# A change to a kernel

A Trainium2 kernel in raw Bass. Each change is traced through the code before it is run; then its result is given, and at the end why.

## The inputs

From the reference program:

~~~python
kernel_name = 'mk_metaformer_d1_conv_nchw256_r4_e2d788'
_drawn_inputs = setup_inputs
def setup_inputs(seed: int=0):
    np.random.seed(seed)
    _w = jnp.asarray
    def _rec_inputs():
        import jax
        import jax.numpy as jnp
        _gk = jax.random.key(seed)
        x = -0.000125 + 0.9999 * jax.random.normal(jax.random.fold_in(_gk, 1), (32, 64, 16, 16), jnp.float32)
        return x
    x = _rec_inputs()
    def _L0_conv_setup():
        import jax, jax.numpy as jnp
        import numpy as np
        _E2M1_GRID = np.array([0.0, 0.5, 1.0, 1.5, 2.0, 3.0, 4.0, 6.0], dtype=np.float32)
        _E2M1_MIDS = np.array([0.25, 0.75, 1.25, 1.75, 2.5, 3.5, 5.0], dtype=np.float32)
        _BLOCK = 16
        def fake_quant_nvfp4(t):
            shape = t.shape
            v = t.reshape(-1, _BLOCK)
            amax = jnp.max(jnp.abs(v), axis=-1, keepdims=True)
            exp = jnp.ceil(jnp.log2(jnp.maximum(amax, jnp.float32(1e-30)) / 6.0))
            scale = jnp.where(amax > 0, jnp.exp2(exp), jnp.float32(1.0))
            u = v / scale
            a = jnp.abs(u)
            grid = jnp.asarray(_E2M1_GRID, dtype=t.dtype)
            mids = jnp.asarray(_E2M1_MIDS, dtype=t.dtype)
            idx = jnp.digitize(a, mids)
            q = jnp.sign(u) * grid[idx]
            return (q * scale).reshape(shape)
        key = jax.random.key(seed)
        kx, kw = jax.random.split(key)
        x = jax.random.normal(kx, (32, 64, 16, 16), dtype=jnp.float32)
        w = jax.random.normal(kw, (64, 64, 3, 3), dtype=jnp.float32) * 0.05
        return {'x': x, 'w': w}
    _L0_conv_all = _L0_conv_setup()
    _L0_conv_in = {k: v for k, v in _L0_conv_all.items() if k in ('w',)}
    del _L0_conv_all
    def _L0_ffn_setup():
        import jax, jax.numpy as jnp
        import numpy as np
        B, T, D, H, E = (16, 1024, 64, 128, 8)
        key = jax.random.key(seed)
        ks = jax.random.split(key, 5)
        x = jax.random.normal(ks[0], (B, T, D), dtype=jnp.float32)
        gate_w = jax.random.normal(ks[1], (D, E), dtype=jnp.float32) * 0.02
        gate_b = jnp.zeros((E,), dtype=jnp.float32)
        W1 = jax.random.normal(ks[2], (E, D, H), dtype=jnp.float32) * 0.02
        b1 = jnp.zeros((E, H), dtype=jnp.float32)
        W2 = jax.random.normal(ks[3], (E, H, D), dtype=jnp.float32) * 0.02
        b2 = jnp.zeros((E, D), dtype=jnp.float32)
        return {'x': x, 'gate_w': gate_w, 'gate_b': gate_b, 'W1': W1, 'b1': b1, 'W2': W2, 'b2': b2}
    _L0_ffn_all = _L0_ffn_setup()
    _L0_ffn_in = {k: v for k, v in _L0_ffn_all.items() if k in ('gate_w', 'gate_b', 'W1', 'b1', 'W2', 'b2')}
    del _L0_ffn_all
    return {'x': x, 'L0_conv_w': _L0_conv_in['w'], 'L0_ffn_gate_w': _L0_ffn_in['gate_w'], 'L0_ffn_gate_b': _L0_ffn_in['gate_b'], 'L0_ffn_W1': _L0_ffn_in['W1'], 'L0_ffn_b1': _L0_ffn_in['b1'], 'L0_ffn_W2': _L0_ffn_in['W2'], 'L0_ffn_b2': _L0_ffn_in['b2']}
def setup_inputs(seed=0):
    import zlib
    import numpy as np
    out = dict(_drawn_inputs(seed))
    spreads = {'L0_ffn_gate_b': (0.0, 0.666), 'L0_ffn_b1': (0.0, 0.8), 'L0_ffn_b2': (0.0, 0.592)}
    factors = {'L0_ffn_gate_w': 5.115, 'L0_ffn_W1': 8.0, 'L0_ffn_W2': 8.0}
    for name, (base, spread) in spreads.items():
        noise = np.random.default_rng([zlib.crc32(name.encode()), seed]).standard_normal(out[name].shape)
        drawn = base * np.exp(spread * noise) if base else spread * noise
        out[name] = jnp.asarray(drawn.astype(out[name].dtype))
    for name, factor in factors.items():
        out[name] = (out[name] * factor).astype(out[name].dtype)
    return out
~~~

## The kernel

This version passes the check below. Parts that the changes do not touch are left out, as marked.

~~~python
import concourse.bass as bass
from concourse import mybir
from contextlib import ExitStack
IMAGES, CH, SIDE = 32, 64, 16
PIX = SIDE * SIDE
EXPERTS, HIDDEN = 8, 128
TAPS = 9
PAIRS = IMAGES // 2
NCH = 8
COLS = PAIRS * PIX
W = COLS // NCH
TILES = W // 128
GROUPS = 2 * TILES
CTOK = GROUPS * 128
BLK = 16
PAD = SIDE + 2
HALF_IN = CH // 2
WBLK = HALF_IN * TAPS // BLK
# ... lines 19 to 21 left out
H_PAIR = [0, 1, 2, 0, 1, 2, 0, 1]
G2_LAG = 2
EXP_MASK = 0x7F800000
MANT_TOP = 0x00400000
SIGN_BIT = -0x80000000
ABS_MASK = 0x7FFFFFFF
MAGIC = 1.5 * 2.0 ** 22
ONE_BITS_2 = 0x7F000000
BELOW_4_3 = 1.33333325386047363281
AMAX_FLOOR = 1e-30
WSCALE = 2.0 ** 13
E2M1_MIDS = (5.0, 3.5, 2.5, 1.75, 1.25, 0.75, 0.25)
def program(nc, x, conv_w, gate_w, gate_b, W1, b1, W2, b2, out):
    fp32, fp16, bf16 = mybir.dt.float32, mybir.dt.float16, mybir.dt.bfloat16
    i32, u32 = mybir.dt.int32, mybir.dt.uint32
    ALU, ACT, AX = mybir.AluOpType, mybir.ActivationFunctionType, mybir.AxisListType
    ds = bass.ds
# ... lines 39 to 42 left out
    W2_d = W2.rearrange("e h d -> h e d")
    row_of = lambda v: v.rearrange("(a n) -> a n", a=1)
    ctx = ExitStack()
    with ctx:
        def sb(name, shape, dt=fp32):
            return ctx.enter_context(nc.sbuf_tensor(name, shape, dt))
        def sem(name):
            return ctx.enter_context(nc.semaphore(name))
        x_sb = sb("x_sb", [128, COLS])
        x2 = sb("x2", [128, COLS])
        work = sb("work", [128, COLS])
        p_sb = work[:, :].rearrange("p (k n) -> p k n", k=P_RING)
        xn = sb("xn", [128, COLS])
        qpad = sb("qpad", [128, PAIRS, PAD, PAD], bf16)
        hl = sb("hl", [128, NCH, GROUPS, 2, CH], fp16)
        xT = sb("xT", [128, NCH * CTOK], fp16)
# ... lines 59 to 66 stand in the diff
        lcur = sb("lcur", [128, GROUPS, EXPERTS])
        top = sb("top", [128, GROUPS, 8])
        topi = sb("topi", [128, GROUPS, 8], u32)
        esum = sb("esum", [128, GROUPS])
        rsum = sb("rsum", [128, GROUPS])
        sel1 = sb("sel1", [128, GROUPS, EXPERTS])
        sel2 = sb("sel2", [128, GROUPS, EXPERTS])
        sel = sb("sel", [128, GROUPS, EXPERTS])
        picked = sb("picked", [128, GROUPS, EXPERTS])
        gate = sb("gate", [128, EXPERTS, GROUPS])
        gateT = sb("gateT", [EXPERTS * GROUPS, 128])
        gate8 = sb("gate8", [128, CTOK])
        grow = sb("grow", [1, EXPERTS * CTOK])
        gbc = sb("gbc", [128, EXPERTS, CTOK])
        o_sb = sb("o_sb", [128, 2, W])
# ... lines 82 to 84 left out
        stack_id = sb("stack_id", [128, CH], bf16)
        iota_i = sb("iota_i", [128, GROUPS, EXPERTS], i32)
        iota_e = sb("iota_e", [128, GROUPS, EXPERTS])
        eps1 = sb("eps1", [128, 1])
        eps2 = sb("eps2", [128, 1])
        NW = EXPERTS * HIDDEN
        w_raw = sb("w_raw", [128, NW + EXPERTS])
        scratch = gbc[:, :, :].rearrange("p e n -> p (e n)")
        w_sc = scratch[:, 0:NW + EXPERTS]
        w_hi = sb("w_hi", [128, NW + EXPERTS], fp16)
        w_lo = sb("w_lo", [128, NW + EXPERTS], fp16)
# ... lines 96 to 99 left out
        w_back = sb("w_back", [128, EXPERTS + 1])
        w2_sb = sb("w2_sb", [128, EXPERTS, CH])
        b1_raw = sb("b1_raw", [EXPERTS, HIDDEN])
        b1_sb = sb("b1_sb", [128, EXPERTS])
        b2_sb = sb("b2_sb", [128, CH])
        gb_row = sb("gb_row", [1, EXPERTS])
        gb_sb = sb("gb_sb", [128, EXPERTS])
# ... lines 107 to 112 stand in the diff
        cw_scale = sb("cw_scale", [128, WBLK])
        cw_x = sb("cw_x", [128, TAPS, 2, 2, HALF_IN], bf16)
        cw_bd = sb("cw_bd", [128, TAPS, 2, CH], bf16)
        ps = ctx.enter_context(nc.psum_tensor("ps", [128, 8 * W], fp32))
        ACC, SPARE = 6, 7
        CWT = (NCH - 2) * W
        B1T = NCH * W - 128
        x_in = [sem(f"x_in{c}") for c in range(NCH)]
        w_in = sem("w_in")
        cw_in = sem("cw_in")
        w2_in = sem("w2_in")
        b_in = sem("b_in")
# ... lines 125 to 131 stand in the diff
        w_hi_ready = sem("w_hi_ready")
# ... lines 133 to 138 stand in the diff
        b1T_ready = sem("b1T_ready")
        b1_ready = sem("b1_ready")
        dve_link = sem("dve_link")
        cent1 = sem("cent1")
# ... lines 143 to 151 stand in the diff
        cent2 = sem("cent2")
# ... lines 153 to 158 stand in the diff
        hlT_ready = sem("hlT_ready")
        xT_ready = sem("xT_ready")
        logits_done = sem("logits_done")
        z_ready = sem("z_ready")
        exp_ready = sem("exp_ready")
        gate_ready = sem("gate_ready")
        gateT_done = sem("gateT_done")
        gateT_ready = sem("gateT_ready")
        gate8_zero = sem("gate8_zero")
# ... lines 168 to 178 left out
        def wait_alone(eng, *waits):
            held = []
            for k, (_, v) in enumerate(waits):
                if not isinstance(v, int):
# ... lines 183 to 188 left out
            for (s, _), v in zip(waits, held):
                eng.wait_ge(s, v)
        def bank(b, n=W):
            return ps[:, ds(b * W, n)]
        def by_group(ap):
            return ap.rearrange("p (g c) -> p g c", c=CH)
        @block.sync
        def _(sp):
            for c in range(NCH):
                sp.dma_start(x_sb[:, c * W:(c + 1) * W].rearrange("p (q n) -> p q n", n=PIX),
                             x_d[:, 2 * c:2 * c + 2, :]).then_inc(x_in[c], 16)
            def gate_rows(c):
                wait_alone(sp, (gateT_ready, c + 1))
                if not (isinstance(c, int) and c == 0):
                    wait_alone(sp, (gbc_ready, UNITS * c))
                sp.dma_start(grow[0:1, :], gateT[:, :]).then_inc(grow_in, 16)
                if not (isinstance(c, int) and c == 0):
                    wait_alone(sp, (g2_done, UNITS * (c - 1) + 1))
                sp.dma_start(gate8[0:EXPERTS, :], gateT[:, :]).then_inc(gate8_in, 16)
            def store(c, slot):
# ... lines 209 to 215 stand in the diff
                for s in range(2):
                    store(2 * i + s, s)
                    gate_rows(2 * i + s + 2)
            store(NCH - 2, 0)
            store(NCH - 1, 1)
            for s in range(2):
                sp.wait_ge(o_stored[s], 16 * (NCH // 2))
        @block.gpsimd
        def _(pool):
            count = [0]
            def link(ins):
                count[0] += 1
                ins.then_inc(pool_link, 1)
                pool.wait_ge(pool_link, count[0])
            pool.memset(center[:, :], 0.0)
            pool.memset(identf[:, :], 0.0)
            link(pool.memset(identh[:, :], 0.0))
            pool.memset(center[0:CH, 0:CH], -1.0 / CH)
            link(pool.memset(center[CH:128, CH:128], -1.0 / CH))
            diag = dict(compare_op=ALU.not_equal, base=0, pattern=[[-1, 128]], channel_multiplier=1)
            pool.affine_select(out=center[:, :], in_=center[:, :], fill=1.0 - 1.0 / CH, **diag).then_inc(const_ready, 1)
            pool.affine_select(out=identf[:, :], in_=identf[:, :], fill=1.0, **diag).then_inc(const_ready, 1)
            pool.affine_select(out=identh[:, :], in_=identh[:, :], fill=1.0, **diag).then_inc(const_ready, 1)
            link(pool.memset(stack_id[:, :], 0.0))
            link(pool.affine_select(out=stack_id[:, :], in_=stack_id[:, :], fill=1.0, compare_op=ALU.not_equal,
                                    base=0, pattern=[[-1, CH]], channel_multiplier=1))
            pool.affine_select(out=stack_id[:, :], in_=stack_id[:, :], fill=1.0, compare_op=ALU.not_equal,
                               base=-CH, pattern=[[-1, CH]], channel_multiplier=1).then_inc(const_ready, 1)
            pool.memset(eps1[:, :], LN1_EPS)
# ... lines 245 to 252 stand in the diff
                               w_raw[:, 0:NW].rearrange("p (e h) -> p e h", e=EXPERTS),
                               w_inv[:, 0:EXPERTS].unsqueeze(2).to_broadcast([128, EXPERTS, HIDDEN]), ALU.mult)
            pool.tensor_tensor(w_sc[:, NW:NW + EXPERTS], w_raw[:, NW:NW + EXPERTS],
                               w_inv[:, EXPERTS:EXPERTS + 1].to_broadcast([128, EXPERTS]), ALU.mult).then_inc(w_sc_ready, 1)
            pool.wait_ge(w_hi_ready, 1)
            pool.tensor_tensor(w_lo[:, :], w_sc[:, :], w_hi[:, :], ALU.subtract).then_inc(w_lo_ready, 1)
            pool.wait_ge(b_in, 64)
# ... lines 260 to 266 stand in the diff
                                   ALU.subtract).then_inc(q_ready, 1)
            with pool.Fori(0, NCH) as c:
                pool.wait_ge(xh_ready, c + 1)
                pool.tensor_tensor(hl[:, ds(c, 1), :, 1, :].rearrange("p z (r t) c -> p (z t) r c", r=2),
                                   xn[:, ds(c * W, W)].rearrange("p (t r c) -> p t r c", r=2, c=CH),
                                   hl[:, ds(c, 1), :, 0, :].rearrange("p z (r t) c -> p (z t) r c", r=2),
                                   ALU.subtract).then_inc(xl_ready, 1)
            def broadcast_gates(c):
                pool.wait_ge(grow_in, 16 * (c + 1))
                for e in range(EXPERTS):
                    if not (isinstance(c, int) and c == 0):
# ... lines 278 to 280 left out
            with pool.Fori(1, NCH) as c:
                broadcast_gates(c)
        @block.scalar
        def _(act):
            for half in range(2):
                act.dma_start(cw[half * CH:(half + 1) * CH, :], cw_d[half, :, :]).then_inc(cw_in, 16)
# ... lines 287 to 298 stand in the diff
            def deviation(c, summed, eps, ready):
                act.wait_ge(summed, c + 1)
# ... lines 301 to 306 stand in the diff
                deviation(c - 1, ss1, eps1, std1)
            deviation(NCH - 1, ss1, eps1, std1)
            act.wait_ge(w_sc_ready, 1)
            act.activation(w_hi[:, :], w_sc[:, :], ACT.Copy).then_inc(w_hi_ready, 1)
            act.wait_ge(b1T_ready, 1)
            act.activation(b1_sb[:, :], ps[:, B1T:B1T + EXPERTS], ACT.Copy).then_inc(b1_ready, 1)
            act.wait_ge(cwT_ready, 1)
            act.wait_ge(cwx_zero, 1)
            for r in range(2):
                lanes = slice(r * CH, (r + 1) * CH)
# ... lines 317 to 327 stand in the diff
                               xn[:, ds(c * W, W)].rearrange("p (t r c) -> p t r c", r=2, c=CH), ACT.Copy).then_inc(xh_ready, 1)
            def take_xT(c):
                act.wait_ge(hlT_ready, c + 1)
                act.activation(xT[:, ds(c * CTOK, CTOK)], ps[:, :].bitcast(fp16)[:, ds(c * CTOK, CTOK)], ACT.Copy).then_inc(xT_ready, 1)
# ... lines 332 to 346 stand in the diff
                if not (isinstance(c, int) and c == 0):
                    act.wait_ge(grow_in, 16 * c)
                    act.wait_ge(gate8_in, 16 * c)
                act.activation(gateT[:, :], ps[0:EXPERTS * GROUPS, SPARE * W:SPARE * W + 128], ACT.Copy).then_inc(gateT_ready, 1)
            def gelus(c, last=False):
                for u in range(UNITS):
# ... lines 353 to 361 stand in the diff
        @block.vector
        def _(dve):
            count = [0]
            base = [0]
            def link(ins, stand=False):
                count[0] += 1
                ins.then_inc(dve_link, 1)
                if stand:
                    wait_alone(dve, (dve_link, base[0] + count[0]))
                else:
                    dve.wait_ge(dve_link, base[0] + count[0])
            def loop(first, last, per, body):
                start = count[0]
                with dve.Fori(first, last) as c:
                    base[0], count[0] = (c - first) * per + start, 0
# ... lines 377 to 386 stand in the diff
            link(dve.tensor_reduce(cw_max[:, :], blocks(cw), AX.X, ALU.max, apply_absolute_value=True))
            link(dve.tensor_scalar(cw_max[:, :], cw_max[:, :], AMAX_FLOOR, BELOW_4_3, ALU.max, ALU.mult))
            link(dve.tensor_scalar(cw_pow[:, :].bitcast(i32), cw_max[:, :].bitcast(i32), EXP_MASK, None, ALU.bitwise_and))
            link(dve.tensor_scalar(cw_inv[:, :].bitcast(i32), cw_pow[:, :].bitcast(i32), -1.0, float(ONE_BITS_2), ALU.mult, ALU.add))
# ... lines 391 to 432 stand in the diff
            link(dve.tensor_scalar(w_inv[:, :].bitcast(i32), w_pow[:, :].bitcast(i32), -1.0, float(ONE_BITS_2), ALU.mult, ALU.add))
# ... lines 434 to 460 stand in the diff
                l = logit[:, ds(c, 1), :, :].rearrange("p z g e -> p (z g) e")
                link(dve.scalar_tensor_tensor(l, ps[:, ds(c * W, GROUPS * EXPERTS)].rearrange("p (g e) -> p g e", e=EXPERTS),
                                              w_back[:, EXPERTS:EXPERTS + 1],
                                              gb_sb[:, :].unsqueeze(1).to_broadcast([128, GROUPS, EXPERTS]), ALU.mult, ALU.add))
                m = lmax[:, ds(c, 1), :].rearrange("p z g -> p (z g)")
# ... lines 466 to 472 stand in the diff
                for g in groups:
                    last = dve.max(top[:, g, :], lcur[:, g, :])
                link(last, stand=True)
            def route_index(groups):
# ... lines 477 to 492 stand in the diff
                                  wide_e(rsum[:, :].unsqueeze(2)), ALU.mult).then_inc(gate_ready, 1)
            def weigh(c, u):
                n = UNITS * c + u
                dve.wait_ge(gelu_done, n + 1)
                dve.wait_ge(gbc_ready, n + 1)
                if not (isinstance(n, int) and n < P_RING):
                    dve.wait_ge(g2_done, n - P_RING + 1)
                dve.tensor_tensor(p_sb[:, u % P_RING, :], bank(2 * H_PAIR[u], 2 * W), gbc[:, u, :],
                                  ALU.mult).then_inc(p_ready, 1)
            def finish(c, slot, stored):
                dve.wait_ge(g2_done, UNITS * (c + 1))
                if stored is not None:
                    dve.wait_ge(o_stored[slot], stored)
                dve.tensor_tensor(o_sb[:, slot, :], bank(ACC), x2[:, ds(c * W, W)], ALU.add).then_inc(o_ready, 1)
            def ffn(c, slot_before, stored, route=True, first=False):
                for u in range(UNITS):
# ... lines 509 to 527 stand in the diff
            start = count[0]
            with dve.Fori(1, (NCH - 2) // 2) as i:
                base[0], count[0] = (i - 1) * (2 * PER) + start, 0
                for s in range(2):
                    ffn(2 * i + 1 + s, s, 16 * i)
                assert count[0] == 2 * PER, count[0]
            base[0], count[0] = 0, start + 2 * PER * ((NCH - 2) // 2 - 1)
            ffn(NCH - 1, 0, 16 * (NCH // 2 - 1), route=False)
            finish(NCH - 1, 1, 16 * (NCH // 2 - 1))
        @block.tensor
        def _(pe):
            pe.wait_ge(const_ready, 5)
            def center_chunk(c, src, done):
                for t in range(TILES):
                    col = c * W + t * 128
                    last = pe.matmul(ps[:, col:col + 128], src[:, col:col + 128], center[:, :], start=True, stop=True)
                last.then_inc(done, 1)
# ... lines 545 to 547 left out
            for c in range(NCH):
                if c == NCH - 2:
                    pe.wait_ge(xn1_ready, NCH)
                    pe.wait_ge(cwx_ready, 1)
                    for k in range(TAPS):
                        last = pe.matmul(ps[:, CWT + k * CH:CWT + (k + 1) * CH],
                                         cw_x[:, k, :, :, :].rearrange("p a b c -> p (a b c)"), stack_id[:, :],
                                         start=True, stop=True)
                    last.then_inc(cwT_ready, 1)
                    pe.wait_ge(b_in, 64)
                    pe.transpose(ps[:, B1T:B1T + EXPERTS], b1_raw[:, :], identf[0:EXPERTS, 0:EXPERTS]).then_inc(b1T_ready, 1)
                    pe.wait_ge(cwbd_ready, 2)
                    pe.wait_ge(b1_ready, 1)
                pe.wait_ge(xn1_ready, c + 1)
                for t in range(TILES):
                    col = c * W + t * 128
                    last = pe.transpose(ps[:, col:col + 128], xn[:, col:col + 128], identf[:, :])
                last.then_inc(xnT_ready, 1)
            with pe.Fori(0, NCH) as c:
                pe.wait_ge(q_ready, c + 1)
                for k in range(TAPS):
                    last = pe.matmul(bank(c), cw_bd[:, k, :, :].rearrange("p r o -> p (r o)"),
                                     qpad[:, ds(2 * c, 2), k // 3:k // 3 + SIDE, k % 3:k % 3 + SIDE],
                                     start=(k == 0), stop=(k == TAPS - 1))
                last.then_inc(conv_done, 1)
            for c in range(NCH):
                pe.wait_ge(x2_ready, c + 1)
                center_chunk(c, x2, cent2)
            def transpose_halves(c):
                pe.wait_ge(xl_ready, c + 1)
                for g in range(GROUPS):
                    col = c * CTOK + g * 128
                    last = pe.transpose(ps[:, :].bitcast(fp16)[:, col:col + 128],
                                        hl[:, c, g, :, :].rearrange("p z c -> p (z c)"), identh[:, :])
                last.then_inc(hlT_ready, 1)
            def logits(c):
                pe.wait_ge(xT_ready, c + 1)
                for g in range(GROUPS):
                    for wgt in (w_hi, w_lo):
                        last = pe.matmul(ps[:, c * W + g * EXPERTS:c * W + (g + 1) * EXPERTS],
                                         xT[:, c * CTOK + g * 128:c * CTOK + (g + 1) * 128], wgt[:, NW:NW + EXPERTS],
                                         start=(wgt is w_hi), stop=(wgt is w_lo))
                last.then_inc(logits_done, 1)
            pe.wait_ge(w_lo_ready, 1)
            for c in range(NCH):
                transpose_halves(c)
                if c >= 2:
                    logits(c - 2)
            logits(NCH - 2)
            logits(NCH - 1)
# ... lines 598 to 603 stand in the diff
                             gate[:, :, :].rearrange("p e g -> p (e g)"), identf[:, :]).then_inc(gateT_done, 1)
            def first_product(c, u):
                if isinstance(c, int) and c == 0:
                    if u < 3:
                        pe.wait_ge(z_ready, 2 * (u + 1))
                    else:
                        pe.wait_ge(p_ready, u - 2)
# ... lines 611 to 614 left out
                for w_half in (w_hi, w_lo):
                    for r in range(2):
                        last = pe.matmul(bank(2 * H_PAIR[u] + r), w_half[:, u * HIDDEN:(u + 1) * HIDDEN],
                                         xT[:, ds(c * CTOK + r * W, W)], start=(w_half is w_hi), stop=(w_half is w_lo))
                last.then_inc(g1_done, 1)
            def second_product(c, u):
                if u == 0:
# ... lines 622 to 627 stand in the diff
                pe.wait_ge(p_ready, UNITS * c + u + 1)
                for r in range(2):
                    last = pe.matmul(ps[r * CH:(r + 1) * CH, ACC * W:(ACC + 1) * W], w2_sb[:, u, :],
                                     p_sb[:, u % P_RING, r * W:(r + 1) * W], start=False, stop=(u == UNITS - 1))
                last.then_inc(g2_done, 1)
# ... lines 633 to 646 stand in the diff
            ffn(NCH - 1, route=False)
            for u in range(UNITS - G2_LAG, UNITS):
                second_product(NCH - 1, u)
def kernel(x, L0_conv_w, L0_ffn_gate_w, L0_ffn_gate_b, L0_ffn_W1, L0_ffn_b1, L0_ffn_W2, L0_ffn_b2):
    import numpy as np
    import concourse.bacc as bacc
    from concourse import mybir as mb
    from concourse.bass_utils import run_bass_kernel_spmd
    nc = bacc.Bacc("TRN2", target_bir_lowering=False, num_devices=1)
    given = dict(x=x, conv_w=L0_conv_w, gate_w=L0_ffn_gate_w, gate_b=L0_ffn_gate_b,
                 W1=L0_ffn_W1, b1=L0_ffn_b1, W2=L0_ffn_W2, b2=L0_ffn_b2)
# ... lines 658 to 664 left out
~~~

## The check

Each version is built for the chip and then run in the instruction-level simulator with its race detector on. The run must end, and the outputs must be finite and agree with the reference within bounds. A version can fail by a data race, a semaphore race, a deadlock, NaN or inf, wrong values, a read of memory that it has not written, or a refusal by the build. The simulator fills memory that was never written with NaN and refuses most reads of bytes that still belong to an earlier tile.

## Change 1, to the kernel above

~~~diff
--- before.py
+++ after.py
@@ -59,8 +59,6 @@
         ssum = sb("ssum", [128, NCH, GROUPS])
         std = sb("std", [128, NCH, GROUPS])
         rstd = sb("rstd", [128, NCH, GROUPS])
-        amax = sb("amax", [128, W // BLK])
-        bscale = sb("bscale", [128, W // BLK])
         logit = sb("logit", [128, NCH, GROUPS, EXPERTS])
         lmax = sb("lmax", [128, NCH, GROUPS])
         ex = sb("ex", [128, NCH, GROUPS, EXPERTS])
@@ -107,6 +105,10 @@
         cw = sb("cw", [128, HALF_IN * TAPS])
         CWN = HALF_IN * TAPS
         cw_u, cw_a, cw_n, cw_m = (scratch[:, 2 * NW + k * CWN:2 * NW + (k + 1) * CWN] for k in range(4))
+        cw_steps = scratch[:, 2 * NW + 4 * CWN:2 * NW + 11 * CWN].rearrange("p (k n) -> p k n", k=7)
+        BLKS = W // BLK
+        amax, bscale = (scratch[:, (6 + k) * NW:(6 + k) * NW + NCH * BLKS].rearrange("p (c b) -> p c b", c=NCH)
+                        for k in range(2))
         cw_max = sb("cw_max", [128, WBLK])
         cw_pow = sb("cw_pow", [128, WBLK])
         cw_inv = sb("cw_inv", [128, WBLK])
@@ -125,7 +127,7 @@
         const_ready = sem("const_ready")
         pool_link = sem("pool_link")
         border_zero = sem("border_zero")
-        waits_amax = sem("w_amax_ready")
+        w_amax_ready = sem("w_amax_ready")
         w_gmax_ready = sem("w_gmax_ready")
         w_inv_ready = sem("w_inv_ready")
         w_sc_ready = sem("w_sc_ready")
@@ -133,6 +135,8 @@
         w_lo_ready = sem("w_lo_ready")
         gb_ready = sem("gb_ready")
         cwx_zero = sem("cwx_zero")
+        cw_abs_ready = sem("cw_abs_ready")
+        cw_level_ready = sem("cw_level_ready")
         cwx_ready = sem("cwx_ready")
         cwT_ready = sem("cwT_ready")
         cwbd_ready = sem("cwbd_ready")
@@ -143,9 +147,15 @@
         sq1 = sem("sq1")
         ss1 = sem("ss1")
         std1 = sem("std1")
+        rstd1 = sem("rstd1")
         xn1_ready = sem("xn1_ready")
         xnT_ready = sem("xnT_ready")
+        block_max = sem("block_max")
+        block_bound = sem("block_bound")
+        block_magic = sem("block_magic")
+        exponent_ready = sem("exponent_ready")
         magic_ready = sem("magic_ready")
+        biased_ready = sem("biased_ready")
         q_ready = sem("q_ready")
         conv_done = sem("conv_done")
         x2_ready = sem("x2_ready")
@@ -153,6 +163,7 @@
         sq2 = sem("sq2")
         ss2 = sem("ss2")
         std2 = sem("std2")
+        rstd2 = sem("rstd2")
         xn2_ready = sem("xn2_ready")
         xh_ready = sem("xh_ready")
         xl_ready = sem("xl_ready")
@@ -209,7 +220,11 @@
                 wait_alone(sp, (o_ready, c + 1))
                 sp.dma_start(out_d[:, ds(2 * c, 2), :],
                              o_sb[:, slot, :].rearrange("p (q n) -> p q n", n=PIX)).then_inc(o_stored[slot], 16)
-            sp.wait_ge(gate8_zero, 1)
+            sp.dma_start(b1_raw[:, :], b1).then_inc(b_in, 16)
+            sp.dma_start(gb_row[0:1, :], row_of(gate_b)).then_inc(b_in, 16)
+            sp.dma_start(w2_sb[:, :, :], W2_d).then_inc(b_in, 16)
+            sp.wait_ge(gate8_zero, 2)
+            sp.dma_start(b2_sb[0:EXPERTS, :], b2).then_inc(b_in, 16)
             gate_rows(0)
             gate_rows(1)
             with sp.Fori(0, (NCH - 2) // 2) as i:
@@ -245,8 +260,18 @@
             pool.memset(eps2[:, :], LN2_EPS)
             link(pool.iota(iota_i[:, :, :], pattern=[[0, GROUPS], [1, EXPERTS]], base=0, channel_multiplier=0))
             pool.tensor_copy(iota_e[:, :, :], iota_i[:, :, :]).then_inc(const_ready, 1)
-            pool.wait_ge(waits_amax, 1)
+            pool.memset(cw_bd[:, :, :, :].rearrange("p a b c -> p (a b c)").bitcast(fp32), 0.0)
+            pool.memset(cw_x[:, :, :, :, :].rearrange("p a b c d -> p (a b c d)").bitcast(fp32), 0.0).then_inc(cwx_zero, 1)
+            pool.wait_ge(cw_abs_ready, 1)
+            for k, (mid, step) in enumerate(zip(E2M1_MIDS, (4.0, 2.0, 2.0, 1.0, 1.0, 1.0, 1.0))):
+                last = pool.tensor_scalar(cw_steps[:, k, :], cw_a[:, :], mid, step, ALU.is_ge, ALU.mult)
+            link(last)
+            pool.wait_ge(w_amax_ready, 1)
             pool.partition_all_reduce(w_gmax[:, :], w_amax[:, :], 128, bass.bass_isa.ReduceOp.max).then_inc(w_gmax_ready, 1)
+            link(pool.tensor_tensor(cw_steps[:, 0:3, :], cw_steps[:, 0:3, :], cw_steps[:, 3:6, :], ALU.add))
+            link(pool.tensor_tensor(cw_steps[:, 0, :], cw_steps[:, 0, :], cw_steps[:, 1, :], ALU.add))
+            link(pool.tensor_tensor(cw_steps[:, 2, :], cw_steps[:, 2, :], cw_steps[:, 6, :], ALU.add))
+            pool.tensor_tensor(cw_m[:, :], cw_steps[:, 0, :], cw_steps[:, 2, :], ALU.add).then_inc(cw_level_ready, 1)
             pool.memset(qpad[:, :, :, :].rearrange("p a b c -> p (a b c)").bitcast(fp32), 0.0).then_inc(border_zero, 1)
             pool.wait_ge(w_inv_ready, 1)
             pool.tensor_tensor(w_sc[:, 0:NW].rearrange("p (e h) -> p e h", e=EXPERTS),
@@ -260,7 +285,7 @@
             pool.partition_broadcast(gb_sb[:, :], gb_row[0:1, :], 128).then_inc(gb_ready, 1)
             pool.wait_ge(border_zero, 1)
             with pool.Fori(0, NCH) as c:
-                pool.wait_ge(magic_ready, c + 1)
+                pool.wait_ge(biased_ready, c + 1)
                 pool.tensor_tensor(qpad[:, ds(2 * c, 2), 1:SIDE + 1, 1:SIDE + 1],
                                    work[:, ds(c * W, W)].rearrange("p (q h w) -> p q h w", q=2, h=SIDE),
                                    xn[:, ds(c * W, W)].rearrange("p (q h w) -> p q h w", q=2, h=SIDE),
@@ -287,12 +312,8 @@
             for half in range(2):
                 act.dma_start(w_raw[half * CH:(half + 1) * CH, 0:NW].rearrange("p (e h) -> p e h", e=EXPERTS),
                               W1_d).then_inc(w_in, 16)
+            for half in range(2):
                 act.dma_start(w_raw[half * CH:(half + 1) * CH, NW:NW + EXPERTS], gate_w).then_inc(w_in, 16)
-            act.dma_start(b1_raw[:, :], b1).then_inc(b_in, 16)
-            act.dma_start(gb_row[0:1, :], row_of(gate_b)).then_inc(b_in, 16)
-            act.wait_ge(gate8_zero, 2)
-            act.dma_start(b2_sb[0:EXPERTS, :], b2).then_inc(b_in, 16)
-            act.dma_start(w2_sb[:, :, :], W2_d).then_inc(b_in, 16)
             def square(c, centered, squared):
                 act.wait_ge(centered, c + 1)
                 act.activation(work[:, ds(c * W, W)], bank(c), ACT.Square).then_inc(squared, 1)
@@ -301,6 +322,7 @@
                 act.activation(std[:, ds(c, 1), :], ssum[:, ds(c, 1), :], ACT.Sqrt, bias=eps[:, 0:1],
                                scale=1.0 / CH).then_inc(ready, 1)
             act.wait_ge(const_ready, 5)
+            act.activation(std[:, 0, 0:1], eps1[:, 0:1], ACT.Sqrt)
             square(0, cent1, sq1)
             with act.Fori(1, NCH) as c:
                 square(c, cent1, sq1)
@@ -317,11 +339,6 @@
                 last = act.activation(cw_bd[lanes, :, r, :],
                                       ps[lanes, CWT:CWT + TAPS * CH].rearrange("p (k o) -> p k o", k=TAPS), ACT.Copy)
                 last.then_inc(cwbd_ready, 1)
-            square(0, cent2, sq2)
-            with act.Fori(1, NCH) as c:
-                square(c, cent2, sq2)
-                deviation(c - 1, ss2, eps2, std2)
-            deviation(NCH - 1, ss2, eps2, std2)
             def high_half(c):
                 act.wait_ge(xn2_ready, c + 1)
                 act.activation(hl[:, ds(c, 1), :, 0, :].rearrange("p z (r t) c -> p (z t) r c", r=2),
@@ -332,15 +349,18 @@
             def exponential(c):
                 act.wait_ge(z_ready, c + 1)
                 act.activation(ex[:, ds(c, 1), :, :], ex[:, ds(c, 1), :, :], ACT.Exp).then_inc(exp_ready, 1)
-            high_half(0)
-            high_half(1)
-            high_half(2)
-            with act.Fori(3, NCH) as c:
-                high_half(c)
-                take_xT(c - 3)
-            for c in range(NCH - 3, NCH):
-                take_xT(c)
-            with act.Fori(0, NCH) as c:
+            for step in range(NCH + 6):
+                if step < NCH:
+                    square(step, cent2, sq2)
+                if 0 <= step - 1 < NCH:
+                    deviation(step - 1, ss2, eps2, std2)
+                if 0 <= step - 3 < NCH:
+                    high_half(step - 3)
+                if 0 <= step - 5 < NCH:
+                    take_xT(step - 5)
+                if step >= NCH + 2:
+                    exponential(step - NCH - 2)
+            for c in range(4, NCH):
                 exponential(c)
             def take_gateT(c):
                 act.wait_ge(gateT_done, c + 1)
@@ -353,9 +373,10 @@
                     act.wait_ge(g1_done, UNITS * c + u + 1)
                     h = bank(2 * H_PAIR[u], 2 * W)
                     act.activation(h, h, ACT.Gelu, bias=b1_sb[:, u:u + 1], scale=w_back[:, u:u + 1]).then_inc(gelu_done, 1)
-                    if u == 5 and not last:
+                    if u == 6 and not last:
                         take_gateT(c + 1)
             take_gateT(0)
+            act.activation(std[:, 0, 0:1], eps1[:, 0:1], ACT.Gelu)
             with act.Fori(0, NCH - 1) as c:
                 gelus(c)
             gelus(NCH - 1, last=True)
@@ -377,10 +398,6 @@
                     body(c)
                     assert count[0] == per, count[0]
                 base[0], count[0] = 0, start + per * (last - first)
-            dve.memset(cw_x[:, :, :, :, :].rearrange("p a b c d -> p (a b c d)").bitcast(fp32), 0.0)
-            dve.memset(cw_bd[:, :, :, :].rearrange("p a b c -> p (a b c)").bitcast(fp32), 0.0).then_inc(cwx_zero, 1)
-            dve.memset(gate8[:, :], 0.0).then_inc(gate8_zero, 1)
-            dve.memset(b2_sb[:, :], 0.0).then_inc(gate8_zero, 1)
             dve.wait_ge(cw_in, 32)
             blocks = lambda t: t[:, :].rearrange("p (b k) -> p b k", k=BLK)
             wide = lambda t: t[:, :].unsqueeze(2).to_broadcast([128, WBLK, BLK])
@@ -391,42 +408,41 @@
             dve.tensor_scalar(cw_scale[:, :], cw_pow[:, :], 0.125, None, ALU.mult)
             link(dve.tensor_scalar(cw_inv[:, :], cw_inv[:, :], 4.0, None, ALU.mult))
             link(dve.tensor_tensor(blocks(cw_u), blocks(cw), wide(cw_inv), ALU.mult))
-            link(dve.tensor_scalar(cw_a[:, :].bitcast(i32), cw_u[:, :].bitcast(i32), ABS_MASK, None, ALU.bitwise_and))
-            link(dve.tensor_scalar(cw_n[:, :], cw_a[:, :], E2M1_MIDS[0], 2.0, ALU.is_ge, ALU.mult))
-            link(dve.scalar_tensor_tensor(cw_m[:, :], cw_a[:, :], E2M1_MIDS[1], cw_n[:, :], ALU.is_ge, ALU.add))
-            link(dve.scalar_tensor_tensor(cw_n[:, :], cw_a[:, :], E2M1_MIDS[2], cw_m[:, :], ALU.is_ge, ALU.add))
-            link(dve.tensor_scalar(cw_m[:, :], cw_n[:, :], 2.0, None, ALU.mult))
-            src, dst = cw_m, cw_n
-            for mid in E2M1_MIDS[3:]:
-                link(dve.scalar_tensor_tensor(dst[:, :], cw_a[:, :], mid, src[:, :], ALU.is_ge, ALU.add))
-                src, dst = dst, src
+            dve.tensor_scalar(cw_a[:, :].bitcast(i32), cw_u[:, :].bitcast(i32), ABS_MASK, None,
+                              ALU.bitwise_and).then_inc(cw_abs_ready, 1)
             dve.tensor_scalar(cw_u[:, :].bitcast(i32), cw_u[:, :].bitcast(i32), SIGN_BIT, None, ALU.bitwise_and)
-            link(dve.tensor_scalar(blocks(cw_a), blocks(src), 1.0, None, ALU.mult))
-            link(dve.tensor_tensor(blocks(dst), blocks(cw_a), wide(cw_scale), ALU.mult))
-            link(dve.tensor_tensor(cw_a[:, :].bitcast(i32), dst[:, :].bitcast(i32), cw_u[:, :].bitcast(i32), ALU.bitwise_or))
-            for half in range(2):
-                lanes = slice(half * CH, (half + 1) * CH)
-                for r in range(2):
-                    last = dve.tensor_copy(cw_x[lanes, :, r, half, :],
-                                           cw_a[lanes, :].rearrange("p (i k) -> p k i", k=TAPS))
-            last.then_inc(cwx_ready, 1)
             dve.wait_ge(w_in, 64)
             dve.tensor_reduce(w_amax[:, 0:EXPERTS], w_raw[:, 0:NW].rearrange("p (e h) -> p e h", e=EXPERTS), AX.X,
                               ALU.max, apply_absolute_value=True)
             dve.tensor_reduce(w_amax[:, EXPERTS:EXPERTS + 1], w_raw[:, NW:NW + EXPERTS], AX.X,
-                              ALU.max, apply_absolute_value=True).then_inc(waits_amax, 1)
+                              ALU.max, apply_absolute_value=True).then_inc(w_amax_ready, 1)
+            dve.memset(gate8[:, :], 0.0).then_inc(gate8_zero, 1)
+            dve.memset(b2_sb[:, :], 0.0).then_inc(gate8_zero, 1)
             def wide_groups(t, c):
                 return t[:, ds(c, 1), :].rearrange("p z g -> p (z g)").unsqueeze(2).to_broadcast([128, GROUPS, CH])
             def reduce_squares(c, squared, summed):
                 dve.wait_ge(squared, c + 1)
                 dve.tensor_reduce(ssum[:, ds(c, 1), :].rearrange("p z g -> p (z g)"),
                                   by_group(work[:, ds(c * W, W)]), AX.X, ALU.add).then_inc(summed, 1)
-            def normalise(c, deviations, ready):
+            def invert(c, deviations, inverted):
                 dve.wait_ge(deviations, c + 1)
-                link(dve.reciprocal(rstd[:, ds(c, 1), :], std[:, ds(c, 1), :]))
+                dve.reciprocal(rstd[:, ds(c, 1), :], std[:, ds(c, 1), :]).then_inc(inverted, 1)
+            def normalise(c, inverted, ready):
+                dve.wait_ge(inverted, c + 1)
                 dve.tensor_tensor(by_group(xn[:, ds(c * W, W)]), by_group(bank(c)), wide_groups(rstd, c),
                                   ALU.mult).then_inc(ready, 1)
-            loop(0, NCH, 0, lambda c: reduce_squares(c, sq1, ss1))
+            def layernorm(squared, summed, deviations, inverted, ready):
+                reduce_squares(0, squared, summed)
+                reduce_squares(1, squared, summed)
+                invert(0, deviations, inverted)
+                with dve.Fori(2, NCH) as c:
+                    normalise(c - 2, inverted, ready)
+                    reduce_squares(c, squared, summed)
+                    invert(c - 1, deviations, inverted)
+                normalise(NCH - 2, inverted, ready)
+                invert(NCH - 1, deviations, inverted)
+                normalise(NCH - 1, inverted, ready)
+            layernorm(sq1, ss1, std1, rstd1, xn1_ready)
             dve.wait_ge(w_gmax_ready, 1)
             link(dve.tensor_scalar(w_gmax[:, :], w_gmax[:, :], AMAX_FLOOR, None, ALU.max))
             link(dve.tensor_scalar(w_pow[:, :].bitcast(i32), w_gmax[:, :].bitcast(i32), EXP_MASK, None, ALU.bitwise_and))
@@ -434,27 +450,64 @@
             dve.tensor_scalar(w_back[:, :], w_pow[:, :], 1.0 / WSCALE, None, ALU.mult)
             link(dve.tensor_scalar(w_inv[:, :], w_inv[:, :], WSCALE, None, ALU.mult))
             dve.engine_nop().then_inc(w_inv_ready, 1)
-            loop(0, NCH, 1, lambda c: normalise(c, std1, xn1_ready))
-            def magic(c):
+            dve.wait_ge(cw_level_ready, 1)
+            link(dve.tensor_tensor(blocks(cw_a), blocks(cw_m), wide(cw_scale), ALU.mult))
+            link(dve.tensor_tensor(cw_n[:, :].bitcast(i32), cw_a[:, :].bitcast(i32), cw_u[:, :].bitcast(i32), ALU.bitwise_or))
+            dve.wait_ge(cwx_zero, 1)
+            for half in range(2):
+                lanes = slice(half * CH, (half + 1) * CH)
+                for r in range(2):
+                    last = dve.tensor_copy(cw_x[lanes, :, r, half, :],
+                                           cw_n[lanes, :].rearrange("p (i k) -> p k i", k=TAPS))
+            last.then_inc(cwx_ready, 1)
+            blk = lambda a: a.rearrange("p (b k) -> p b k", k=BLK)
+            def block_maxima(c):
                 dve.wait_ge(xnT_ready, c + 1)
-                blk = lambda a: a.rearrange("p (b k) -> p b k", k=BLK)
-                cols = ds(c * W, W)
-                m = xn[:, cols]
-                link(dve.tensor_reduce(amax[:, :], blk(bank(c)), AX.X, ALU.max, apply_absolute_value=True))
-                link(dve.tensor_scalar(amax[:, :], amax[:, :], AMAX_FLOOR, BELOW_4_3 * 2.0 ** 20, ALU.max, ALU.mult))
-                link(dve.tensor_scalar(bscale[:, :].bitcast(i32), amax[:, :].bitcast(i32), EXP_MASK, MANT_TOP,
-                                       ALU.bitwise_and, ALU.bitwise_or))
-                link(dve.tensor_scalar(m.bitcast(i32), bank(c).bitcast(i32), EXP_MASK, None, ALU.bitwise_and))
-                link(dve.scalar_tensor_tensor(blk(m), blk(m), MAGIC, bscale[:, :].unsqueeze(2).to_broadcast([128, W // BLK, BLK]),
-                                              ALU.mult, ALU.max))
-                dve.tensor_tensor(work[:, cols], bank(c), m, ALU.add).then_inc(magic_ready, 1)
-            loop(0, NCH, 5, magic)
+                dve.tensor_reduce(amax[:, ds(c, 1), :].rearrange("p z b -> p (z b)"), blk(bank(c)), AX.X, ALU.max, apply_absolute_value=True).then_inc(block_max, 1)
+            def exponents(c):
+                dve.tensor_scalar(xn[:, ds(c * W, W)].bitcast(i32), bank(c).bitcast(i32), EXP_MASK, None,
+                                  ALU.bitwise_and).then_inc(exponent_ready, 1)
+            def block_bounds(c):
+                dve.wait_ge(block_max, c + 1)
+                dve.tensor_scalar(amax[:, ds(c, 1), :], amax[:, ds(c, 1), :], AMAX_FLOOR, BELOW_4_3 * 2.0 ** 20,
+                                  ALU.max, ALU.mult).then_inc(block_bound, 1)
+            def block_magics(c):
+                dve.wait_ge(block_bound, c + 1)
+                dve.tensor_scalar(bscale[:, ds(c, 1), :].bitcast(i32), amax[:, ds(c, 1), :].bitcast(i32), EXP_MASK, MANT_TOP,
+                                  ALU.bitwise_and, ALU.bitwise_or).then_inc(block_magic, 1)
+            def magics(c):
+                dve.wait_ge(block_magic, c + 1)
+                dve.wait_ge(exponent_ready, c + 1)
+                m = blk(xn[:, ds(c * W, W)])
+                dve.scalar_tensor_tensor(m, m, MAGIC, bscale[:, ds(c, 1), :].rearrange("p z b -> p (z b)").unsqueeze(2).to_broadcast([128, BLKS, BLK]),
+                                         ALU.mult, ALU.max).then_inc(magic_ready, 1)
+            def bias(c):
+                dve.wait_ge(magic_ready, c + 1)
+                dve.tensor_tensor(work[:, ds(c * W, W)], bank(c), xn[:, ds(c * W, W)], ALU.add).then_inc(biased_ready, 1)
+            block_maxima(0)
+            exponents(0)
+            block_bounds(0)
+            block_magics(0)
+            block_maxima(1)
+            magics(0)
+            exponents(1)
+            with dve.Fori(1, NCH - 1) as c:
+                block_bounds(c)
+                bias(c - 1)
+                block_magics(c)
+                block_maxima(c + 1)
+                magics(c)
+                exponents(c + 1)
+            block_bounds(NCH - 1)
+            bias(NCH - 2)
+            block_magics(NCH - 1)
+            magics(NCH - 1)
+            bias(NCH - 1)
             def residual(c):
                 dve.wait_ge(conv_done, c + 1)
                 dve.tensor_tensor(x2[:, ds(c * W, W)], bank(c), x_sb[:, ds(c * W, W)], ALU.add).then_inc(x2_ready, 1)
             loop(0, NCH, 0, residual)
-            loop(0, NCH, 0, lambda c: reduce_squares(c, sq2, ss2))
-            loop(0, NCH, 1, lambda c: normalise(c, std2, xn2_ready))
+            layernorm(sq2, ss2, std2, rstd2, xn2_ready)
             dve.wait_ge(gb_ready, 1)
             def shifted_logits(c):
                 dve.wait_ge(logits_done, c + 1)
@@ -466,7 +519,8 @@
                 link(dve.tensor_reduce(m, l, AX.X, ALU.max))
                 dve.tensor_tensor(ex[:, ds(c, 1), :, :].rearrange("p z g e -> p (z g) e"), l,
                                   m.unsqueeze(2).to_broadcast([128, GROUPS, EXPERTS]), ALU.subtract).then_inc(z_ready, 1)
-            loop(0, NCH, 2, shifted_logits)
+            for c in range(3):
+                shifted_logits(c)
             def route_copy(c):
                 link(dve.tensor_copy(lcur[:, :, :], logit[:, ds(c, 1), :, :].rearrange("p z g e -> p (z g) e")), stand=True)
             def route_max(groups):
@@ -477,16 +531,19 @@
                 for g in groups:
                     last = dve.max_index(topi[:, g, :], top[:, g, :], lcur[:, g, :])
                 link(last)
-            def route_gates(c):
-                e = ex[:, ds(c, 1), :, :].rearrange("p z g e -> p (z g) e")
-                wide_e = lambda a: a.to_broadcast([128, GROUPS, EXPERTS])
+            wide_e = lambda a: a.to_broadcast([128, GROUPS, EXPERTS])
+            def ex_of(c):
+                return ex[:, ds(c, 1), :, :].rearrange("p z g e -> p (z g) e")
+            def route_sum(c):
                 dve.wait_ge(exp_ready, c + 1)
-                dve.tensor_reduce(esum[:, :], e, AX.X, ALU.add)
+                dve.tensor_reduce(esum[:, :], ex_of(c), AX.X, ALU.add)
+            def route_select():
                 dve.tensor_tensor(sel1[:, :, :], iota_e[:, :, :], wide_e(topi[:, :, 0:1]), ALU.is_equal)
                 link(dve.tensor_tensor(sel2[:, :, :], iota_e[:, :, :], wide_e(topi[:, :, 1:2]), ALU.is_equal))
+            def route_gates(c):
                 dve.reciprocal(rsum[:, :], esum[:, :])
                 link(dve.tensor_tensor(sel[:, :, :], sel1[:, :, :], sel2[:, :, :], ALU.add))
-                link(dve.tensor_tensor(picked[:, :, :], e, sel[:, :, :], ALU.mult))
+                link(dve.tensor_tensor(picked[:, :, :], ex_of(c), sel[:, :, :], ALU.mult))
                 if not (isinstance(c, int) and c == 0):
                     dve.wait_ge(gateT_done, c)
                 dve.tensor_tensor(gate[:, :, :].rearrange("p e g -> p g e"), picked[:, :, :],
@@ -509,19 +566,30 @@
                     weigh(c, u)
                     if u == G2_LAG - 1 and not first:
                         finish(c - 1, slot_before, stored)
-                    if route:
-                        if u == 0:
-                            route_copy(c + 1)
-                            route_max(range(GROUPS))
-                        if u == 2:
-                            route_index(range(GROUPS))
-                        if u == 3:
-                            route_gates(c + 1)
+                    if route and u == 0:
+                        route_copy(c + 1)
+                        route_sum(c + 1)
+                    if route and u == 1:
+                        route_max(range(GROUPS // 2))
+                    if route and u == 2:
+                        route_max(range(GROUPS // 2, GROUPS))
+                    if route and u == 3:
+                        route_index(range(GROUPS))
+                    if route and u == 4:
+                        route_select()
+                    if route and u == 5:
+                        route_gates(c + 1)
             route_copy(0)
             route_max(range(GROUPS))
+            shifted_logits(3)
             route_index(range(GROUPS))
+            shifted_logits(4)
+            route_sum(0)
+            route_select()
             route_gates(0)
-            PER = 6
+            for c in range(5, NCH):
+                shifted_logits(c)
+            PER = 7
             ffn(0, None, None, first=True)
             ffn(1, 0, None)
             ffn(2, 1, None)
@@ -598,6 +666,7 @@
             def transpose_gates(c):
                 if isinstance(c, int) and c == 0:
                     pe.wait_ge(gate_ready, 1)
+                    pe.wait_ge(z_ready, NCH)
                 else:
                     wait_alone(pe, (gate_ready, c + 1), (gateT_ready, c))
                 pe.transpose(ps[0:EXPERTS * GROUPS, SPARE * W:SPARE * W + 128],
@@ -622,6 +691,8 @@
                     pe.wait_ge(gate8_in, 16 * (c + 1))
                     if not (isinstance(c, int) and c == 0):
                         pe.wait_ge(o_ready, c)
+                    if isinstance(c, int) and c == 0:
+                        pe.wait_ge(z_ready, ACC + 1)
                     for r in range(2):
                         pe.matmul(ps[r * CH:(r + 1) * CH, ACC * W:(ACC + 1) * W], b2_sb[:, :], gate8[:, r * W:(r + 1) * W],
                                   start=True, stop=False)
@@ -633,14 +704,14 @@
             def ffn(c, route=True, first=False):
                 for u in range(UNITS):
                     first_product(c, u)
+                    if first and u == 0:
+                        transpose_gates(0)
                     if u >= G2_LAG:
                         second_product(c, u - G2_LAG)
                     elif not first:
                         second_product(c - 1, u - G2_LAG + UNITS)
-                    if u == 5 and route:
+                    if u == 6 and route:
                         transpose_gates(c + 1)
-            pe.wait_ge(z_ready, NCH)
-            transpose_gates(0)
             ffn(0, first=True)
             with pe.Fori(1, NCH - 1) as c:
                 ffn(c)
~~~

### Trace

1. Hunks in order.
   - `amax` and `bscale` move from own tensors to `[128, 8, 32]` views of `scratch` (the bytes of `gbc`); `cw_steps` is a new view there.
   - `waits_amax` becomes `w_amax_ready`; new semaphores `cw_abs_ready`, `cw_level_ready`, `rstd1/2`, `block_max`, `block_bound`, `block_magic`, `exponent_ready`, `biased_ready`.
   - The small loads (`b1_raw`, `gb_row`, `w2_sb`, `b2_sb`) move from the Scalar queue to sync.
   - Pool takes the zeroing of `cw_bd`, `cw_x` and the weight levels; its quantiser loop waits on `biased_ready`.
   - Scalar: dummy Sqrt and Gelu into `std`, a `range(NCH + 6)` interleaving, `take_gateT` at u=6.
   - Vector: pipelined layernorm and quantiser, routing split over u=0..5, `PER` = 7.
   - Tensor: `transpose_gates(0)` inside the first `ffn`, new `z_ready` waits.

2. Scratch layout. `W` = 512, `NW` = 1024, `CWN` = 288. `w_sc` takes 0..1032, the four `cw_*` 2048..3200, `cw_steps` 3200..5216, `amax` 6144..6400, `bscale` 7168..7424, in 8192 columns. Nothing overlaps. Can `broadcast_gates(0)` write `gbc` too early? It waits `grow_in` 16, which follows `gateT_ready`, `gateT_done` and `gate_ready`, all after the quantiser on Vector. That chain orders it.

3. Weight levels. Old doubled weights for mids 5, 3.5, 2.5 and the rest were 4, 2, 2, 1, 1, 1, 1; the new steps match. Sums: 0..2 += 3..5, 0 += 1, 2 += 6, then 0 + 2: all seven planes, each once. Every dependent Pool add has a `link`. `cw_a` is reused by Vector only after `cw_level_ready`, which is behind every Pool reader. Is `cw_u` overwritten while `cw_a` is made from it? Both are same-shape Vector operations in one FIFO with no wait between them; the later one likely touches each element after the earlier has read it, and reads no output of it. The later read of `cw_u` comes after a linked wait on a younger Vector instruction.

4. Zeroing. `cwx_zero` is now incremented once, by the `cw_x` memset, which follows the `cw_bd` memset on Pool. Each Q7 core runs its share in order, so completion of the second on all eight cores implies the first. Vector waits `cwx_zero` before `cw_x`; Scalar's existing `act.wait_ge(cwx_zero, 1)` guards `cw_bd`.

5. Loads. `b_in` still receives four times 16 and its printed waits are for 64. `sp.wait_ge(gate8_zero, 2)` precedes both the `b2_sb` load and the first `gate8` load, so the removed Scalar wait is replaced. Vector's two memsets wait only on earlier loads. `w_in` still reaches 64.

6. Layernorm. Prologue: reduce 0, 1, invert 0. At c=2: normalise 0 (rstd ≥ 1), reduce 2, invert 1. At c=7: normalise 5, reduce 7, invert 6. Tail: normalise 6, invert 7, normalise 7. First pass on Scalar: square c, deviation c-1; deviation 0 needs only `ss1` 1. Each wait has an earlier producer.
   The dummy Sqrt writes `std[:, 0, 0:1]`; deviation 0 writes it after `ss1`, which follows `sq1` from a younger Scalar instruction. The dummy Gelu comes after `exponential` waits on `z_ready`, beyond the last `invert`. `eps1` is covered by `const_ready` 5.

7. Early cross-engine order. Tensor stops at c=6 on `cwx_ready`. Does Vector wait for `xnT_ready` first? No: `cw_x` is filled before `block_maxima(0)`. Pool needs only `cw_abs_ready` and `w_amax_ready` for the levels, both given before the layernorm, and `w_inv_ready` precedes the `cw_level_ready` wait. Scalar's waits for `w_sc_ready`, `b1T_ready` and `cwT_ready` therefore resolve.

8. Quantiser. Before the loop: maxima 0, exponents 0, bounds 0, magics of block 0, maxima 1, `magics(0)`, exponents 1. c=1: bounds 1, bias 0, block magic 1, maxima 2, `magics(1)`, exponents 2. c=6 ends with maxima 7 and exponents 7; the tail runs bounds 7, bias 6, block magic 7, `magics(7)`, bias 7. `exponents(c)` overwrites `xn` after `xnT_ready` c+1. Pool's `biased_ready` is incremented by the add that `magic_ready` once marked, so `work` is complete. Convolution overwrites bank c only after `q_ready`, beyond the bias read.

9. Second pass on Scalar. Step 3: square 3, deviation 2, high half 0; `xn2_ready` 1 comes at Vector's c=2. Step 5 takes xT 0, after Pool's low half and Tensor's transpose. Step 10: xT 5, exponential 0, which needs logits 0 only. Step 13 does exponential 3; the tail does 4..7. Vector's `shifted_logits(3)` and `(4)` precede `route_sum(0)`, which needs exponential 0. No cycle. Square c and normalise c use bank c in sequence; hlT c fills that bank after `xl_ready`.

10. Routing. Links per `ffn`: copy 1, maxima 2, index 1, select 1, gates 2, total 7 = `PER`. `esum` is written at u=0 and read at u=5 behind five linked waits. `lcur` and `top` are rewritten after the linked `route_index`.

11. Tensor start. `first_product(0,0)` writes banks 0 and 1 after `z_ready` 2. `transpose_gates(0)` waits `z_ready` 8 before bank 7; could that hang? `shifted_logits(5..7)` follow `route_gates(0)` on Vector and need only logits, issued earlier on Tensor. Bank 6 is guarded by `z_ready` 7.

12. Move to u=6. Tensor issues first product 6 and second product 4, then waits for the next gate, which Vector writes after weigh 5; weigh 5 needs gelu 5, whose product was issued already. Scalar does gelu 6, then `take_gateT`. Sync's `gate_rows(c + 1)` needs gates of c broadcast and `g2_done` 8c+1, both earlier. Consistent.

13. Weighing. No fault follows from the printed lines. The riskiest access is `amax`/`bscale` in bytes later used by `gbc`; `pool.wait_ge(grow_in, 16 * (c + 1))` closes it, and `PER = 7` agrees with the links. Lines left out, such as the waits inside `broadcast_gates`, decide nothing new. The version is expected to pass.

Verdict before the run: it passes the check (chance of passing: 86 in 100).

### Result

The version passed the check.

## Why change 1 passed

A near version failed with a data race:

~~~text
RaceCondition: Single-core race (core 0)
WRITE(amax) without proper synchronization with prior op READ(amax) which is DVE instruction #53, but this WRITE is only synchronized with DVE instructions through #52.
Prior Instruction I-664 : DVE TensorScalarPtr wait:S[block_bound]>=1 out=[dt.int32@bscale_set:[[32, 128], [1, 32]]] in=[dt.int32@amax_set:[[32, 128], [1, 32]], 2139095040, 4194304] op0=AluOpType.bitwise_and reverse0=False op1=AluOpType.bitwise_or reverse1=False apply_transpose=False is_tensor_scalar_addr=False is_scalar_tensor_tensor=False is_tensor_tensor_scan=False negate_second_output=False  update:S[block_magic]++1
[cut]
~~~

From that version to this one (the hunks that bear on the fault; one other is left out):

~~~diff
--- before.py
+++ after.py
@@ -60,6 +60,4 @@
         std = sb("std", [128, NCH, GROUPS])
         rstd = sb("rstd", [128, NCH, GROUPS])
-        amax = sb("amax", [128, W // BLK])
-        bscale = sb("bscale", [128, W // BLK])
         logit = sb("logit", [128, NCH, GROUPS, EXPERTS])
         lmax = sb("lmax", [128, NCH, GROUPS])
@@ -109,4 +107,7 @@
         cw_u, cw_a, cw_n, cw_m = (scratch[:, 2 * NW + k * CWN:2 * NW + (k + 1) * CWN] for k in range(4))
         cw_steps = scratch[:, 2 * NW + 4 * CWN:2 * NW + 11 * CWN].rearrange("p (k n) -> p k n", k=7)
+        BLKS = W // BLK
+        amax, bscale = (scratch[:, (6 + k) * NW:(6 + k) * NW + NCH * BLKS].rearrange("p (c b) -> p c b", c=NCH)
+                        for k in range(2))
         cw_max = sb("cw_max", [128, WBLK])
         cw_pow = sb("cw_pow", [128, WBLK])
@@ -463,5 +464,5 @@
             def block_maxima(c):
                 dve.wait_ge(xnT_ready, c + 1)
-                dve.tensor_reduce(amax[:, :], blk(bank(c)), AX.X, ALU.max, apply_absolute_value=True).then_inc(block_max, 1)
+                dve.tensor_reduce(amax[:, ds(c, 1), :].rearrange("p z b -> p (z b)"), blk(bank(c)), AX.X, ALU.max, apply_absolute_value=True).then_inc(block_max, 1)
             def exponents(c):
                 dve.tensor_scalar(xn[:, ds(c * W, W)].bitcast(i32), bank(c).bitcast(i32), EXP_MASK, None,
@@ -469,9 +470,9 @@
             def block_bounds(c):
                 dve.wait_ge(block_max, c + 1)
-                dve.tensor_scalar(amax[:, :], amax[:, :], AMAX_FLOOR, BELOW_4_3 * 2.0 ** 20,
+                dve.tensor_scalar(amax[:, ds(c, 1), :], amax[:, ds(c, 1), :], AMAX_FLOOR, BELOW_4_3 * 2.0 ** 20,
                                   ALU.max, ALU.mult).then_inc(block_bound, 1)
             def block_magics(c):
                 dve.wait_ge(block_bound, c + 1)
-                dve.tensor_scalar(bscale[:, :].bitcast(i32), amax[:, :].bitcast(i32), EXP_MASK, MANT_TOP,
+                dve.tensor_scalar(bscale[:, ds(c, 1), :].bitcast(i32), amax[:, ds(c, 1), :].bitcast(i32), EXP_MASK, MANT_TOP,
                                   ALU.bitwise_and, ALU.bitwise_or).then_inc(block_magic, 1)
             def magics(c):
@@ -479,5 +480,5 @@
                 dve.wait_ge(exponent_ready, c + 1)
                 m = blk(xn[:, ds(c * W, W)])
-                dve.scalar_tensor_tensor(m, m, MAGIC, bscale[:, :].unsqueeze(2).to_broadcast([128, W // BLK, BLK]),
+                dve.scalar_tensor_tensor(m, m, MAGIC, bscale[:, ds(c, 1), :].rearrange("p z b -> p (z b)").unsqueeze(2).to_broadcast([128, BLKS, BLK]),
                                          ALU.mult, ALU.max).then_inc(magic_ready, 1)
             def bias(c):
~~~

The weakest place is the running ahead of the Vector queue: `block_maxima(1)` is issued right after `block_magics(0)`, while `block_magics(0)` still reads the block maxima of chunk 0. The only wait of `block_maxima(c)` is `dve.wait_ge(xnT_ready, c + 1)`, which says nothing about an earlier Vector read.

What keeps it right is `amax[:, ds(c, 1), :]` in a `[128, 8, 32]` view. Chunk 1 writes other bytes than chunk 0 reads, and `bscale` is split likewise.

The near version had one `[128, W // BLK]` buffer. Its message names a READ of `amax` by an instruction with `S[block_bound]>=1` and `S[block_magic]++1`, which is `block_magics(0)`. The cut message does not print the writer; it is likely `block_maxima(1)`, the next writer of `amax`. That read is #53 and the write is synchronised only through #52, fitting `block_bounds(0)`, whose increment had been waited for.

The message shows that the checker can refuse an overwrite that no wait orders behind the earlier read, even on one engine; it does not refuse every such overwrite, since the unwaited rewrite of `cw_u` passed. The kernel before the change linked every step on `amax`, so its single buffer was safe.

The new place in `scratch` also holds: columns 6144 to 6400 and 7168 to 7424 overlap no other view printed, and `gbc` is filled behind `grow_in`.

On a chip. No chip run of this version is shown, and a pass in the simulator leaves that open.

The trace in hindsight. Steps 2 and 8 carried the forecast, but only in part. Step 2 closed the overlap with `gbc`; step 8 listed the order "maxima 1, `magics(0)`" and never asked whether maxima 1 overwrites what block magic 0 reads. The per-chunk slices, the real protection, were not named.

Step 10 is false: "behind five linked waits". Between `route_sum` at u=0 and the reciprocal at u=5 stand four: two maxima, index, select.

Step 3 judged the unwaited rewrite of `cw_u` by same-shape streaming order; the pass shows only that the checker accepts it. Step 12's "8c+1" takes `UNITS` as 8 from a left-out line. The doubts about hangs in steps 7, 9 and 11 are settled for the simulator.

To carry over. When a serial chain of linked Vector steps is software-pipelined across chunks, check for each shared scratch buffer whether the next chunk's write is ordered behind the last read of the previous chunk, or lands in a slice of its own.
